# A change to a kernel

A Trainium2 kernel in raw Bass. Each change is traced through the code before it is run; then its result is given, and at the end why.

## The inputs

From the reference program:

~~~python
kernel_name = 'mk_adaln_ffn_d2_seqx_r4_c4c419'
~~~

The reference program's inputs, by name, type and shape:

~~~text
x: float32 [8, 512, 256]
cond_1024: float32 [8, 256]
L0_cond_Wz: float32 [512, 256]
L0_cond_bz: float32 [256]
L0_cond_Wr: float32 [512, 256]
L0_cond_br: float32 [256]
L0_cond_Wh: float32 [512, 256]
L0_cond_bh: float32 [256]
L0_cond_Wp: float32 [256, 256]
L0_cond_bp: float32 [256]
L0_ffn_w1: float32 [1024, 256]
L0_ffn_b1: float32 [1024]
L0_ffn_w2: float32 [256, 1024]
L0_ffn_b2: float32 [256]
L1_cond_weight: float32 [1, 256, 256, 1]
L1_ffn_qweights: int32 [6, 256, 256]
L1_ffn_scales: float32 [6, 256, 16]
L1_ffn_biases: float32 [6, 256]
L1_ffn_lora_a: float32 [6, 32, 256]
L1_ffn_lora_b: float32 [6, 256, 32]
L1_ffn_ln_gamma: float32 [3, 256]
L1_ffn_ln_beta: float32 [3, 256]
~~~

## The kernel

This version passes the check below. Parts that the changes do not touch are left out, as marked.

~~~python
import concourse.bass as bass
from concourse import mybir
from contextlib import ExitStack
FP32 = mybir.dt.float32
BF16 = mybir.dt.bfloat16
FP16 = mybir.dt.float16
INT32 = mybir.dt.int32
ALU = mybir.AluOpType
ACT = mybir.ActivationFunctionType
AX = mybir.AxisListType
P = 128
B, T, D = 8, 512, 256
H = 1024
K2 = D // P
BLK = 16
NBLK = T // BLK
TOK = BLK * B
CHUNK = 4
NPAIR = NBLK // 2
EXACT_STEPS = CHUNK
HC = H // P
R = 32
NL = 6
MAGIC = 12582912.0
GATE_R, GATE_Z, GATE_H, GATE_P = range(4)
def build_program(nc, xT, xrows, yT, Wg, bg, w1T, b1, w2T, b2, condT, qT, scT, mb, mbrow, la, lbT, gam, bet,
                  mixed, out):
    ctx = ExitStack()
    with ctx:
        def sb(name, shape, dt=FP32):
            return ctx.enter_context(nc.sbuf_tensor(name, shape, dt))
        def sem(name):
            return ctx.enter_context(nc.semaphore(name))
# ... lines 34 to 50 left out
        h_ring = sb("h_ring", [P, K2, 2 * BLK, B])
        h_hi = sb("h_hi", [P, K2, B], FP16)
        h_lo = sb("h_lo", [P, K2, B], FP16)
        hp_hi = sb("hp_hi", [P, K2, B], FP16)
        hp_lo = sb("hp_lo", [P, K2, B], FP16)
        hp32 = sb("hp32", [P, K2, B])
        h_half = sb("h_half", [P, K2, B])
        rh_hi = sb("rh_hi", [P, K2, B], FP16)
# ... lines 59 to 85 left out
        u, t2 = u_t2[:, 0:H], u_t2[:, H:2 * H]
        q2 = sb("q2", [P, H], BF16)
        q2T = sb("q2T", [P, HC, P], BF16)
        yo = sb("yo", [P, D])
# ... lines 90 to 123 left out
        banks = [ctx.enter_context(nc.psum_tensor(f"bank{i}", [P, 512], FP32)) for i in range(8)]
        setAB = [[banks[0], banks[1]], [banks[2], banks[3]]]
        setC = [banks[4], banks[5]]
        F = [banks[6], banks[7]]
        Fh = [b[:, :].bitcast(BF16) for b in F]
        def ps_gate(s, gate, m):
            b, t = s // BLK, s % BLK
            if gate == GATE_R:
                return setAB[b][m][:, t * B:(t + 1) * B]
            if gate == GATE_H:
                return setAB[b][m][:, TOK + t * B:TOK + (t + 1) * B]
            if gate == GATE_Z:
                return setC[b][:, m * TOK + t * B:m * TOK + (t + 1) * B]
            o = 2 * TOK + (m * (BLK // CHUNK) + t // CHUNK) * B
            return setC[b][:, o:o + B]
        def norm_bank(bt):
            return banks[3] if bt == 1 else banks[4 * (bt % 2) + 2]
        def low_bank(i):
            return F[0] if i == NL - 1 else F[i % 2]
        def ps_z(s):
            b, t = s // BLK, s % BLK
            return setC[b][:, 0:2 * TOK].rearrange("p (m c) -> p m c", m=2)[:, :, t * B:(t + 1) * B]
        def ps_p(s):
            b, q = s // BLK, (s % BLK) // CHUNK
            return setC[b][:, 2 * TOK:2 * TOK + 64].rearrange("p (m c) -> p m c", m=2)[:, :, q * B:(q + 1) * B]
        ld = {n: sem("ld_" + n) for n in
              ("wh", "wx", "y", "b", "w1", "w2", "b1", "mlpc", "cw", "q0", "q1", "row")}
        con = sem("con")
        ini = sem("ini")
        bias_ok = sem("bias_ok")
        parts_ok = sem("parts_ok")
        half0_ok = sem("half0_ok")
        wsum_ok, wsum_ps = sem("wsum_ok"), sem("wsum_ps")
        winv_ok, wround_ok = sem("winv_ok"), sem("wround_ok")
        wq_ok = sem("wq_ok")
        lora_ps, stage_read = sem("lora_ps"), sem("stage_read")
        row_sum, row_ok = sem("row_sum"), sem("row_ok")
        cn_in, cn_ps, cn_add, cn_pow = (sem("cn_in"), sem("cn_ps"), sem("cn_add"), sem("cn_pow"))
        r_ps, z_ps, h_ps, p_ps = sem("r_ps"), sem("z_ps"), sem("h_ps"), sem("p_ps")
        tr_ok, tz_ok, cand_ok = sem("tr_ok"), sem("tz_ok"), sem("cand_ok")
        php_ok, p32_ok, half_ok = sem("php_ok"), sem("p32_ok"), sem("half_ok")
        rhh_ok, rh32_ok, rhl_ok = sem("rhh_ok"), sem("rh32_ok"), sem("rhl_ok")
        zc_ok = sem("zc_ok")
        hh_ok, h32_ok, hl_ok, pl_ok = sem("hh_ok"), sem("h32_ok"), sem("hl_ok"), sem("pl_ok")
        x_in = [sem(f"x_in{i}") for i in range(2)]
        x_used = sem("x_used")
        fs = {n: sem("f_" + n) for n in
              ("T1", "sq1", "mx1", "st1", "t1", "q1", "TQ1", "EV1", "mm1", "u", "g", "sq2", "mx2",
               "st2", "t2", "q2", "TQ2", "EV2d", "EV2a", "mm2", "y", "o", "chain")}
        f_x = [sem(f"x_rows{i}") for i in range(2)]
        f_st = [sem(f"x1_stored{i}") for i in range(2)]
# ... lines 175 to 184 left out
        def _(sp):
            for gt in range(4):
                sp.dma_start(brow[:, gt, :], bg[gt].rearrange("(a n) -> a n", a=1)).then_inc(ld["b"], 16)
            xv = xT.rearrange("(k p) n -> p k n", p=P)
            def load_block(n, par):
                sp.dma_start(x_blk[:, par, :, :], xv[:, :, bass.ds(n * TOK, TOK)]).then_inc(x_in[par], 16)
            load_block(0, 0)
            for gt in range(3):
                sp.dma_start(wx32[:, :, gt, :], Wg[gt][0:D, :].rearrange("(k p) n -> p k n", p=P)).then_inc(ld["wx"], 16)
            sp.dma_start(y_feat[:, :, :], yT.rearrange("(k p) n -> p k n", p=P)).then_inc(ld["y"], 16)
            for gt in range(4):
                src = Wg[gt] if gt == GATE_P else Wg[gt][D:2 * D, :]
                sp.dma_start(wh32[:, :, gt, :], src.rearrange("(k p) n -> p k n", p=P)).then_inc(ld["wh"], 16)
            sp.dma_start(wstage[0].rearrange("p (k n) -> p k n", k=K2), w1T.rearrange("(k p) n -> p k n", p=P)).then_inc(ld["w1"], 16)
            sp.dma_start(wstage[1].rearrange("p (k n) -> p k n", k=HC), w2T.rearrange("(k p) n -> p k n", p=P)).then_inc(ld["w2"], 16)
# ... lines 200 to 207 left out
            for i in range(NL):
                s = i % 2
                if i >= 2:
                    sp.wait_ge(stage_read, i - 1)
                lsem = ld["q0"] if s == 0 else ld["q1"]
                sp.dma_start(qstage[s], qT[i].rearrange("(k p) n -> p k n", p=P)).then_inc(lsem, 16)
                for k in range(K2):
# ... lines 215 to 218 left out
            def load_x(n, par):
                sp.dma_start(xt[:, par, :], xrows[bass.ds(n * TOK, TOK), :]).then_inc(f_x[par], 16)
            def store_x1(n, par):
                sp.wait_ge(fs["o"], n + 1)
                sp.dma_start(mixed[bass.ds(n * TOK, TOK), :], xo[:, par, :]).then_inc(f_st[par], 16)
            load_x(0, 0)
            load_x(1, 1)
# ... lines 226 to 228 left out
            def rows(j, par):
                store_x1(2 * j + par, par)
                sp.wait_ge(f_st[par], 16 * j + 16)
                load_x(2 * j + 2 + par, par)
# ... lines 233 to 242 left out
            def load_x1(b, s, k, done):
                sp.dma_start(x1[:, s, k, :].rearrange("p (q d) -> p q d", q=2), mv[b, k]).then_inc(done, 16)
# ... lines 245 to 262 left out
        def _(pool):
# ... lines 264 to 305 left out
            def stats(n, layer, width):
# ... lines 307 to 331 left out
                pool.tensor_scalar(to_int[:, layer:layer + 1], c[3], 127.0, c[1], ALU.mult,
                                   ALU.mult).then_inc(fs["st2"] if layer else fs["st1"], 1)
            with pool.Fori(0, NBLK) as n:
                stats(n, 0, D)
# ... lines 336 to 345 left out
        def _(pe):
            def mm(o, l, r, start=False):
                return pe.matmul(o, l, r, start=start, stop=True, skip_group_check=True)
            def fill_bias(b, which, start=True):
                if which < 2:
                    m = which
                    mm(setAB[b][m][:, 0:TOK], bpart[:, GATE_R, m * P:(m + 1) * P], ones_bf[:, :], start=start)
                    mm(setAB[b][m][:, TOK:2 * TOK], bpart[:, GATE_H, m * P:(m + 1) * P], ones_bf[:, :])
                else:
                    for m in range(2):
                        mm(setC[b][:, m * TOK:(m + 1) * TOK], bpart[:, GATE_Z, m * P:(m + 1) * P], ones_bf[:, :],
                           start=start and m == 0)
                        mm(setC[b][:, 2 * TOK + 32 * m:2 * TOK + 32 * m + 32], bpart[:, GATE_P, m * P:(m + 1) * P],
                           ones_bf[:, 0:32])
            def fill_x(b, i, start=False):
                gt, m, k = [GATE_R, GATE_H, GATE_Z][i // 4], (i // 2) % 2, i % 2
                o = {GATE_R: setAB[b][m][:, 0:TOK], GATE_H: setAB[b][m][:, TOK:2 * TOK],
                     GATE_Z: setC[b][:, m * TOK:(m + 1) * TOK]}[gt]
                l = mm(o, wx32[:, k, gt, m * P:(m + 1) * P], x_blk[:, b, k, :], start=start)
                if i == 11:
                    l.then_inc(x_used, 1)
            def if_prev(s, n):
                if not isinstance(n, int) or n > 0:
                    pe.wait_ge(s, n)
            def f_T1(n, hs):
                if_prev(fs["EV2a"], n)
                pe.wait_ge(h32_ok, BLK * n + BLK)
                for k in range(K2):
                    l = pe.transpose(F[1][:, k * P:(k + 1) * P],
                                     h_ring[:, k, hs:hs + BLK, :].rearrange("p t b -> p (t b)"), ident32[:, :])
                l.then_inc(fs["T1"], 1)
            def f_TQ1(n):
                pe.wait_ge(fs["q1"], n + 1)
                if_prev(fs["y"], n)
                for k in range(K2):
                    l = pe.transpose(Fh[0][:, k * P:(k + 1) * P], q1[:, k * P:(k + 1) * P], ident_bf[:, :])
                l.then_inc(fs["TQ1"], 1)
            def f_mm1(n, i):
                c, k = i // 2, i % 2
                if i == 0:
                    pe.wait_ge(fs["EV1"], n + 1)
                    if isinstance(n, int) and n == 0:
                        pe.wait_ge(wq_ok, 2)
                    pe.wait_ge(fs["t1"], n + 1)
                if c >= 2 and k == 0:
                    pe.wait_ge(fs["u"], 4 * n + c - 1)
                l = mm(F[(c + 1) % 2][:, 0:D], q1T[:, k, :], w1q[:, k, c * D:(c + 1) * D], start=(k == 0))
                if k == 1:
                    l.then_inc(fs["mm1"], 1)
            def f_TQ2(n, h):
                half, c = h // 4, h % 4
                if c == 0:
                    pe.wait_ge(fs["q2"], 2 * n + half + 1)
                if h == 0:
                    pe.wait_ge(fs["u"], 4 * n + 4)
                l = pe.transpose(Fh[half][:, c * P:(c + 1) * P], q2[:, h * P:(h + 1) * P], ident_bf[:, :])
                if c == 3:
                    l.then_inc(fs["TQ2"], 1)
            def f_mm2(n, h):
                if h == 0 and isinstance(n, int) and n == 0:
                    pe.wait_ge(wq_ok, 4)
                if h == 0:
                    pe.wait_ge(fs["EV2d"], n + 1)
                if h == 4:
                    pe.wait_ge(fs["EV2a"], n + 1)
                l = mm(F[0][:, 0:D], q2T[:, h, :], w2q[:, h, :], start=(h == 0))
                if h == HC - 1:
                    l.then_inc(fs["mm2"], 1)
# ... lines 414 to 417 left out
            def ffn(n, slot, hs):
                if slot == 0:
                    f_T1(n, hs)
                elif slot == 4:
                    f_TQ1(n)
                for i in MM1.get(slot, ()):
                    f_mm1(n, i)
                for h in TQ2.get(slot, ()):
                    f_TQ2(n, h)
            def ffn_after_p(n, slot):
                for i in MM1_AFTER_P.get(slot, ()):
                    f_mm1(n, i)
                for h in MM2_AFTER_P.get(slot, ()):
                    f_mm2(n, h)
            def ffn_end(n, slot):
                for h in MM2_NEXT.get(slot, ()):
                    f_mm2(n, h)
            HI, LO = 0, 1
            def gate32(s, gt, m, src):
                for k in range(K2):
                    l = mm(ps_gate(s, gt, m), wh32[:, k, gt, m * P:(m + 1) * P], src[:, k])
                return l
            def part(s, gt, m, k, src, which):
                for w in range(3 if which == HI else 2):
                    l = mm(ps_gate(s, gt, m), wpart[w][:, k, gt, m * P:(m + 1) * P], src[:, k, :])
                return l
            def step(j, s, exact):
                t2 = 64 * j + 2 * s
                t1_ = 32 * j + s
                q = 8 * j + s // CHUNK
                first = isinstance(j, int) and j == 0 and s == 0
                after_p = s % CHUNK == 0 and not first
                if exact:
                    if first:
                        src = y_feat
                    elif after_p:
                        pe.wait_ge(p32_ok, q)
                        src = hp32
                    else:
                        pe.wait_ge(h32_ok, t1_)
                        src = h_ring[:, :, s - 1, :]
                    for m in range(2):
                        gate32(s, GATE_R, m, src).then_inc(r_ps, 1)
                    gate32(s, GATE_Z, 0, src)
                    gate32(s, GATE_Z, 1, src).then_inc(z_ps, 1)
                    pe.wait_ge(rh32_ok, t2 + 2)
                    for m in range(2):
                        gate32(s, GATE_H, m, rh32).then_inc(h_ps, 1)
                    return
                hi, lo = (hp_hi, hp_lo) if after_p else (h_hi, h_lo)
                if after_p:
                    pe.wait_ge(php_ok, q)
                for k in range(K2):
                    if not after_p:
                        pe.wait_ge(hh_ok, t2 - 1 + k)
                    for m in range(2):
                        part(s, GATE_R, m, k, hi, HI)
                if not after_p:
                    part(s, GATE_Z, 0, 0, hi, HI)
                pe.wait_ge(pl_ok if after_p else hl_ok, q if after_p else t1_)
                for m in range(2):
                    for k in range(K2):
                        l = part(s, GATE_R, m, k, lo, LO)
                    l.then_inc(r_ps, 1)
                if after_p:
                    part(s, GATE_Z, 0, 0, hi, HI)
                part(s, GATE_Z, 0, 1, hi, HI)
                for k in range(K2):
                    part(s, GATE_Z, 1, k, hi, HI)
                for m in range(2):
                    for k in range(K2):
                        l = part(s, GATE_Z, m, k, lo, LO)
                l.then_inc(z_ps, 1)
                for k in range(K2):
                    pe.wait_ge(rhh_ok, t2 + 1 + k)
                    for m in range(2):
                        if k == 0 and m == 1:
                            pe.wait_ge(tr_ok, t2 + 2)
                        part(s, GATE_H, m, k, rh_hi, HI)
                for k in range(K2):
                    pe.wait_ge(rhl_ok, t2 + 1 + k)
                    for m in range(2):
                        l = part(s, GATE_H, m, k, rh_lo, LO)
                        if k == 1:
                            l.then_inc(h_ps, 1)
            def propagate(j, s, exact):
                t2 = 64 * j + 2 * s
                if exact:
                    pe.wait_ge(h32_ok, 32 * j + s + 1)
                    for m in range(2):
                        l = gate32(s, GATE_P, m, h_ring[:, :, s, :])
                else:
                    for k in range(K2):
                        pe.wait_ge(hh_ok, t2 + 1 + k)
                        for m in range(2):
                            part(s, GATE_P, m, k, h_hi, HI)
                    pe.wait_ge(hl_ok, 32 * j + s + 1)
                    for m in range(2):
                        for k in range(K2):
                            l = part(s, GATE_P, m, k, h_lo, LO)
                l.then_inc(p_ps, 1)
            X_SLOTS = {3: 0, 4: 1, 5: 2, 7: 3, 8: 4, 9: 5, 10: 6, 11: 7, 12: 9, 14: 10, 15: 11}
            X_AFTER_P = {11: 8}
            LOW_RANK = {4: 0, 5: 0, 7: 1, 8: 1, 9: 2, 10: 2, 12: 3, 13: 3, 14: 4, 15: 4, 17: 5, 18: 5}
            def low_rank(i, k):
                if k == 0:
                    pe.wait_ge(ld[f"q{i % 2}"], 16 * 5 * (i // 2 + 1))
                    if i >= 2:
                        pe.wait_ge(stage_read, i if i == NL - 1 else i - 1)
                l = mm(low_bank(i)[:, k * D:(k + 1) * D], lstage[i % 2][:, 0, k * P:(k + 1) * P],
                       lstage[i % 2][:, 1, :], start=(k == 0))
                if k == 1:
                    l.then_inc(lora_ps, 1)
            def init_piece(s):
                if s == 2:
                    pe.wait_ge(wsum_ok, 4)
# ... lines 534 to 549 left out
            def iteration(j, peeled):
                for s in range(2 * BLK):
                    b, slot = s // BLK, s % BLK
                    exact = peeled and s < EXACT_STEPS
                    if peeled and s == EXACT_STEPS:
                        pe.wait_ge(parts_ok, 1)
                    step(j, s, exact)
                    with_ffn = not peeled or b == 1
                    n = 2 * j + b - 1
                    if not peeled:
                        ffn_end(n - 1, slot)
                    if slot == 2:
                        fill_bias(1 - b, 0)
                        fill_bias(1 - b, 1)
                    if slot == 3:
                        pe.wait_ge(x_in[1 - b], 16 * (j + 1 + b))
                    if slot == 14:
                        fill_x(1 - b, X_SLOTS[slot])
                    if with_ffn:
                        ffn(n, slot, (1 - b) * BLK)
                    if peeled:
                        init_piece(s)
                    if slot in X_SLOTS and slot != 14:
                        fill_x(1 - b, X_SLOTS[slot])
                    if s % CHUNK == CHUNK - 1:
                        propagate(j, s, exact)
                        if slot == 3:
                            if s > 3 or not peeled:
                                pe.wait_ge(p32_ok, 8 * j + 4 * b)
                            fill_bias(1 - b, 2)
                        if slot in X_AFTER_P:
                            fill_x(1 - b, X_AFTER_P[slot])
                        if with_ffn:
                            ffn_after_p(n, slot)
            pe.wait_ge(ld["wx"], 16 * 3)
            pe.wait_ge(x_in[0], 16)
            for i in range(12):
                fill_x(0, i, start=i in (0, 2, 8))
            pe.wait_ge(con, 11)
            pe.wait_ge(bias_ok, 1)
            for which in range(3):
                fill_bias(0, which, start=False)
            pe.wait_ge(ld["wh"], 16 * 4)
            pe.wait_ge(ld["y"], 16)
# ... lines 594 to 596 left out
            def Y(a, i):
                return banks[4 * a + i]
            def X(a, i):
                return banks[4 * a + 2 + i]
            def norms(bt):
                for k in range(K2):
                    l = mm(norm_bank(bt)[:, k * P:(k + 1) * P], ones32[:, :], cinv_diag[:, bt, k, :], start=(k == 0))
                l.then_inc(nps[bt % 2], 1)
            def mix_part(bt, k):
# ... lines 606 to 610 left out
                if k == 0 and bt < 4:
                    pe.wait_ge(m_early[xs], 16)
                else:
                    pe.wait_ge(m_x[xs], 32 * (bt // 4) + 16)
                for m in range(2):
# ... lines 616 to 621 left out
            def mix(bt):
                if bt > 1:
                    mix_part(bt, 0)
                mix_part(bt, 1)
            for slot in range(BLK):
                ffn_end(NBLK - 2, slot)
                ffn(NBLK - 1, slot, BLK)
                ffn_after_p(NBLK - 1, slot)
                if slot == 0:
# ... lines 631 to 637 left out
            def linear1(a, pr, blk):
                if blk == 0:
                    pe.wait_ge(hm_ok[a], 2 * pr + 2)
                else:
                    pe.wait_ge(h2[a], 6 * pr + 2 * blk)
                for c in range(4):
                    o = Y(a, c // 2)[:, (c % 2) * D:(c % 2 + 1) * D]
                    mm(o, ones_bf[:, :], mpart[:, blk, :], start=(c % 2 == 0))
                    for k in range(K2):
                        l = mm(o, hm[:, a, k, c * P:(c + 1) * P], wm[:, 2 * blk, k, :])
                    if c % 2:
                        l.then_inc(l1_ps[a], 1)
            def turn(a, pr, blk):
                if blk == 0:
                    pe.wait_ge(cwn_ok[a], pr + 1)
                for c in range(4):
                    if c < 2:
                        pe.wait_ge(yn_ok[a], 2 * (3 * pr + blk) + c + 1)
                    else:
                        pe.wait_ge(yn_act[a], 2 * (3 * pr + blk) + c - 1)
                    for m in range(2):
                        l = pe.transpose(X(a, m)[:, c * P:(c + 1) * P], yn[:, a, c, m * P:(m + 1) * P], ident32[:, :])
                        if c == 3:
                            l.then_inc(tps[a], 1)
# ... lines 662 to 679 left out
            for pr in range(B // 2):
                for blk in range(3):
                    if blk == 0:
# ... lines 683 to 686 left out
                        mix(2 * pr + 1)
                    else:
                        linear1(0, pr, blk)
                        linear2(1, pr, blk - 1)
# ... lines 691 to 696 left out
        def _(act):
            GELU = [(7, 0), (7, 1), (8, 0), (9, 0)]
            SQ2 = [(8, 1), (9, 1), (10, 0), (10, 1)]
            T2 = [(12, 0), (12, 1), (13, 0), (13, 1)]
            def ffn(n, slot, pos):
                at = (slot, pos)
                if at == (0, 1):
                    act.wait_ge(fs["T1"], n + 1)
                    act.activation(t1[:, :], F[1][:, 0:D], ACT.Square, accum_out=f_ss1[:, 0:1]).then_inc(fs["sq1"], 1)
                elif at == (3, 0):
                    act.wait_ge(fs["st1"], n + 1)
                    act.activation(t1[:, :], F[1][:, 0:D], ACT.Copy, bias=MAGIC,
                                   scale=to_int[:, 0:1]).then_inc(fs["t1"], 1)
                elif at in GELU:
                    c = GELU.index(at)
                    act.wait_ge(fs["u"], 4 * n + c + 1)
                    act.activation(u[:, c * D:(c + 1) * D], u[:, c * D:(c + 1) * D], ACT.Gelu).then_inc(fs["g"], 1)
                elif at in SQ2:
                    c = SQ2.index(at)
                    act.wait_ge(fs["g"], 4 * n + c + 1)
                    act.activation(t2[:, c * D:(c + 1) * D], u[:, c * D:(c + 1) * D], ACT.Square,
                                   accum_out=f_ss2[:, c:c + 1]).then_inc(fs["sq2"], 1)
                elif at in T2:
                    c = T2.index(at)
                    act.wait_ge(fs["st2"], n + 1)
                    act.activation(t2[:, c * D:(c + 1) * D], u[:, c * D:(c + 1) * D], ACT.Copy, bias=MAGIC,
                                   scale=to_int[:, 1:2]).then_inc(fs["t2"], 1)
                elif at == (15, 1):
                    act.wait_ge(fs["TQ2"], 2 * n + 2)
                    act.activation(q2T[:, 4:8, :], Fh[1][:, 0:4 * P].rearrange("p (c t) -> p c t", c=4),
                                   ACT.Copy).then_inc(fs["EV2a"], 1)
            def init_piece(s, pos):
                if s < 2:
                    layer, cols = s, slice(pos * H, (pos + 1) * H)
                    act.wait_ge(ld["w1" if layer == 0 else "w2"], 16)
                    if layer:
                        act.wait_ge(wsum_ok, pos + 1)
                    act.activation(wjunk[:, cols], wstage[layer][:, cols], ACT.Abs,
                                   accum_out=wabs[:, layer, pos:pos + 1]).then_inc(wsum_ok, 1)
                elif s == 2 and pos == 0:
                    act.wait_ge(ld["row"], 16)
                    for l in range(3):
                        act.activation(mrem[:, l, :], mrow[:, l, :], ACT.Copy,
                                       accum_out=mmean[:, l:l + 1]).then_inc(row_sum, 1)
            def iteration(j, peeled):
                for s in range(2 * BLK):
                    t2_, t1_, q = 64 * j + 2 * s, 32 * j + s, 8 * j + s // CHUNK
                    b, slot = s // BLK, s % BLK
                    with_ffn = not peeled or b == 1
                    for m in range(2):
                        act.wait_ge(r_ps, t2_ + m + 1)
                        act.activation(tr[:, m, :], ps_gate(s, GATE_R, m), ACT.Tanh, scale=0.5).then_inc(tr_ok, 1)
                    act.wait_ge(z_ps, t1_ + 1)
                    act.activation(tz[:, :, :], ps_z(s), ACT.Tanh, scale=0.5).then_inc(tz_ok, 1)
                    if with_ffn:
                        ffn(2 * j + b - 1, slot, 0)
                    else:
                        init_piece(s, 0)
                    for m in range(2):
                        act.wait_ge(h_ps, t2_ + m + 1)
                        act.activation(cand[:, m, :], ps_gate(s, GATE_H, m), ACT.Tanh).then_inc(cand_ok, 1)
                    if s % CHUNK == CHUNK - 1:
                        act.wait_ge(p_ps, q + 1)
                        act.activation(hp_hi[:, :, :], ps_p(s), ACT.Tanh).then_inc(php_ok, 1)
                        act.activation(hp32[:, :, :], ps_p(s), ACT.Tanh).then_inc(p32_ok, 1)
                        act.wait_ge(p32_ok, q + 1)
                        act.activation(h_half[:, :, :], hp32[:, :, :], ACT.Copy, scale=0.5).then_inc(half_ok, 1)
                    else:
                        act.wait_ge(h32_ok, t1_ + 1)
                        act.activation(h_half[:, :, :], h_ring[:, :, s, :], ACT.Copy, scale=0.5).then_inc(half_ok, 1)
                    if with_ffn:
                        ffn(2 * j + b - 1, slot, 1)
                    else:
                        init_piece(s, 1)
            act.wait_ge(ld["y"], 16)
            act.activation(h_half[:, :, :], y_feat[:, :, :], ACT.Copy, scale=0.5).then_inc(half0_ok, 1)
            iteration(0, True)
            with act.Fori(1, NPAIR) as j:
                iteration(j, False)
            for slot in range(BLK):
                for pos in range(2):
                    ffn(NBLK - 1, slot, pos)
            def copy_mix(bt):
                a, pr = bt % 2, bt // 2
                for m in range(2):
                    act.wait_ge(cps[a], 2 * pr + m + 1)
                    act.activation(hm[:, a, m, :], banks[4 * a + m][:, :], ACT.Copy).then_inc(hm_ok[a], 1)
            def squares(a, pr, blk):
                n = 3 * pr + blk
                for c in range(4):
                    if c % 2 == 0:
                        act.wait_ge(l1_ps[a], 2 * n + c // 2 + 1)
                    act.activation(yn[:, a, c, :], banks[4 * a + c // 2][:, (c % 2) * D:(c % 2 + 1) * D],
                                   ACT.Square, accum_out=mss[:, a, c:c + 1]).then_inc(sq_ok[a], 1)
            def normalise(a, pr, blk):
                n = 3 * pr + blk
                act.wait_ge(rs_ok[a], n + 1)
                for c in range(2, 4):
                    act.activation(yn[:, a, c, :], banks[4 * a + 1][:, (c - 2) * D:(c - 1) * D], ACT.Copy,
                                   scale=mrs[:, a, c:c + 1]).then_inc(yn_act[a], 1)
            def gelus(a, pr, blk):
                n = 3 * pr + blk
                for m in range(2):
                    act.wait_ge(tps[a], 2 * n + m + 1)
                    act.activation(g[:, a, m, :], banks[4 * a + 2 + m][:, :], ACT.Gelu,
                                   bias=betc[:, blk, m:m + 1], scale=gamc[:, blk, m:m + 1]).then_inc(g_ok[a], 1)
# ... lines 803 to 817 left out
        def _(dve):
            n_links = [0]
            def link(ins):
                n_links[0] += 1
                ins.then_inc(ini, 1)
                dve.wait_ge(ini, n_links[0])
            dve.wait_ge(ld["b"], 64)
            dve.wait_ge(con, 11)
            link(dve.tensor_copy(bpart[0:1, :, :], brow[:, :, :]))
            link(dve.tensor_tensor(brem[:, :, :], brow[:, :, :], bpart[0:1, :, :], ALU.subtract))
            link(dve.tensor_copy(btmp[:, :, :], brem[:, :, :]))
            link(dve.tensor_tensor(brow[:, :, :], brem[:, :, :], btmp[:, :, :], ALU.subtract))
            link(dve.tensor_copy(bpart[32:33, :, :], btmp[:, :, :]))
            dve.tensor_copy(bpart[64:65, :, :], brow[:, :, :]).then_inc(bias_ok, 1)
            def split(k, i):
# ... lines 833 to 836 left out
                elif i == 1:
                    l = dve.tensor_tensor(wrem[0], wh32[:, k], wpart[0][:, k], ALU.subtract)
                elif i == 2:
                    l = dve.tensor_copy(wpart[1][:, k], wrem[0])
                elif i == 3:
                    l = dve.tensor_tensor(wrem[1], wrem[0], wpart[1][:, k], ALU.subtract)
                else:
                    l = dve.tensor_copy(wpart[2][:, k], wrem[1])
                link(l)
                if k == 1 and i == 4:
                    dve.tensor_copy(btmp[:, 0, 0:1], btmp[:, 0, 0:1]).then_inc(parts_ok, 1)
            def ffn_scale(layer):
                dve.wait_ge(wsum_ps, layer + 1)
                link(dve.tensor_scalar(wmean[:, layer:layer + 1], F[layer][:, 0:1], 1.0 / (D * H), 1e-5,
                                       ALU.mult, ALU.max))
                dve.tensor_scalar(wdeq[:, layer:layer + 1], wmean[:, layer:layer + 1], 1.0 / 127.0, None, ALU.mult)
                dve.reciprocal(winv[:, layer:layer + 1], wmean[:, layer:layer + 1]).then_inc(winv_ok, 1)
            def ternary(layer, half, piece):
                cols = slice(half * H, (half + 1) * H)
                if piece == 0:
                    if half == 0:
                        dve.wait_ge(wround_ok, layer + 1)
                    link(dve.tensor_scalar(wstage[layer][:, cols], wstage[layer][:, cols], -MAGIC, 1.0, ALU.add, ALU.min))
                else:
                    wq = (w1q, w2q)[layer][:, :, :].rearrange("p k n -> p (k n)")
                    dve.tensor_scalar(wq[:, cols], wstage[layer][:, cols], -1.0, None, ALU.max).then_inc(wq_ok, 1)
            def mix_diagonal(bt):
                if bt == 0:
                    dve.wait_ge(cn_pow, 1)
                for k in range(K2):
                    l = dve.tensor_scalar(cinv_diag[:, bt, k, :], ident32[:, :], cinv[:, k * B + bt:k * B + bt + 1],
                                          None, ALU.mult)
                if bt == B - 1:
                    link(l)
            def layer(i, piece):
# ... lines 872 to 885 left out
                elif piece == 4:
                    link(dve.tensor_scalar(wcol[:, :], wcol[:, :], 1.0 / D, None, ALU.mult))
                    dve.tensor_scalar(wm[:, i, 0, :], wm[:, i, 0, :], wcol[:, 0:1], None, ALU.subtract)
                else:
                    link(dve.tensor_scalar(wm[:, i, 1, :], wm[:, i, 1, :], wcol[:, 1:2], None, ALU.subtract))
            SPLIT = {(0, 0): ((0, 0), (0, 1)), (0, 1): ((0, 2), (0, 3)), (1, 0): ((0, 4), (1, 0)),
                     (1, 1): ((1, 1), (1, 2)), (2, 0): ((1, 3), (1, 4))}
            TERNARY = {(3, 0): ((0, 0, 0), (0, 1, 0)), (3, 1): ((0, 0, 1), (0, 1, 1)), (19, 1): ((1, 0, 0),),
                       (21, 1): ((1, 1, 0),), (26, 1): ((1, 0, 1),), (27, 1): ((1, 1, 1),)}
            DIAGONAL = [(21, 0), (22, 0), (27, 0), (28, 0), (28, 1), (30, 1), (31, 0), (31, 1)]
            LAYERS = {(4, 0): (0, 0), (4, 1): (0, 1), (5, 1): (0, 2), (6, 1): (0, 3), (7, 0): (0, 4), (8, 0): (0, 5),
# ... lines 897 to 901 left out
            def init_piece(s, pos):
# ... lines 903 to 907 left out
                elif (s, pos) == (3, 1):
                    dve.wait_ge(cn_ps, 1)
                    dve.tensor_scalar(cnorm[:, :], F[0][:, 0:K2 * B], 1e-8, None, ALU.add).then_inc(cn_add, 1)
                for t in TERNARY.get((s, pos), ()):
                    ternary(*t)
# ... lines 913 to 916 left out
            U = [(6, 1), (7, 0), (7, 1), (8, 1)]
            MX2 = [(8, 0), (9, 0), (9, 1), (10, 0)]
            Q2 = [(13, 0), (14, 0)]
            def ffn(n, slot, pos):
                at = (slot, pos)
                if at == (1, 0):
                    dve.wait_ge(fs["sq1"], n + 1)
                    dve.tensor_reduce(f_mx1[:, 0:1], F[1][:, 0:D], AX.X, ALU.max,
                                      apply_absolute_value=True).then_inc(fs["mx1"], 1)
                elif at == (3, 1):
                    dve.wait_ge(fs["t1"], n + 1)
                    dve.tensor_scalar(q1[:, :], t1[:, :], -MAGIC, None, ALU.add).then_inc(fs["q1"], 1)
                elif at == (4, 1):
                    dve.wait_ge(fs["TQ1"], n + 1)
                    dve.tensor_copy(q1T[:, :, :], Fh[0][:, 0:2 * P].rearrange("p (c t) -> p c t", c=2)).then_inc(fs["EV1"], 1)
                elif at in U:
                    c = U.index(at)
                    dve.wait_ge(fs["mm1"], 4 * n + c + 1)
                    dve.scalar_tensor_tensor(u[:, c * D:(c + 1) * D], F[(c + 1) % 2][:, 0:D], from_int[:, 0:1],
                                             b1_all[:, c * D:(c + 1) * D], ALU.mult, ALU.add).then_inc(fs["u"], 1)
                elif at in MX2:
                    c = MX2.index(at)
                    dve.wait_ge(fs["g"], 4 * n + c + 1)
                    dve.tensor_reduce(f_mx2[:, c:c + 1], u[:, c * D:(c + 1) * D], AX.X, ALU.max,
                                      apply_absolute_value=True).then_inc(fs["mx2"], 1)
                elif at in Q2:
                    c = Q2.index(at)
                    dve.wait_ge(fs["t2"], 4 * n + 2 * c + 2)
                    dve.tensor_scalar(q2[:, 2 * c * D:2 * (c + 1) * D], t2[:, 2 * c * D:2 * (c + 1) * D], -MAGIC, None,
                                      ALU.add).then_inc(fs["q2"], 1)
                elif at == (13, 1):
                    dve.wait_ge(fs["TQ2"], 2 * n + 1)
                    dve.tensor_copy(q2T[:, 0:4, :], Fh[0][:, 0:4 * P].rearrange("p (c t) -> p c t", c=4)).then_inc(fs["EV2d"], 1)
            def ffn_end(n, half, par, piece):
                if piece == 0:
                    dve.wait_ge(fs["mm2"], n + 1)
                    dve.scalar_tensor_tensor(yo[:, :], F[0][:, 0:D], from_int[:, 1:2], b2_all[:, :], ALU.mult,
                                             ALU.add).then_inc(fs["y"], 1)
                else:
                    dve.wait_ge(fs["y"], n + 1)
                    dve.wait_ge(f_x[par], 16 * half + 16)
                    dve.tensor_tensor(xo[:, par, :], yo[:, :], xt[:, par, :], ALU.add).then_inc(fs["o"], 1)
            rh_reg = [dve.alloc_register(f"rh_count{m}") for m in range(2)]
            zc_reg = [dve.alloc_register(f"zc_count{m}") for m in range(2)]
            def early(counts, regs, peeled):
                if peeled:
                    return counts
                for reg, count in zip(regs, counts):
                    dve.reg_mov(reg, count)
                return [dve.snap(reg) for reg in regs]
            def iteration(j, peeled):
                for s in range(2 * BLK):
                    t3_, t2_, t1_, q = 96 * j + 3 * s, 64 * j + 2 * s, 32 * j + s, 8 * j + s // CHUNK
                    b, slot = s // BLK, s % BLK
                    first = peeled and s == 0
                    with_ffn = not peeled or b == 1
                    nf = 2 * j + b - 1
                    dve.wait_ge(half0_ok, 1) if first else dve.wait_ge(half_ok, t1_)
                    rh_counts = early([t2_ + m + 1 for m in range(2)], rh_reg, peeled)
                    for m in range(2):
                        dve.wait_ge(tr_ok, t2_ + m + 1)
                        dve.scalar_tensor_tensor(rh_hi[:, m, :], tr[:, m, :], 1.0, h_half[:, m, :], ALU.add,
                                                 ALU.mult).then_inc(rhh_ok, 1)
                        dve.scalar_tensor_tensor(rh32[:, m, :], tr[:, m, :], 1.0, h_half[:, m, :], ALU.add,
                                                 ALU.mult).then_inc(rh32_ok, 1)
                    for m in range(2):
                        dve.wait_ge(rh32_ok, rh_counts[m])
                        dve.tensor_tensor(rh_lo[:, m, :], rh32[:, m, :], rh_hi[:, m, :], ALU.subtract).then_inc(rhl_ok, 1)
                    dve.wait_ge(tz_ok, t1_ + 1)
                    dve.scalar_tensor_tensor(keep[:, :, :], tz[:, :, :], 1.0, h_half[:, :, :], ALU.subtract,
                                             ALU.mult).then_inc(zc_ok, 1)
                    if with_ffn:
                        ffn(nf, slot, 0)
                    if peeled:
                        init_piece(s, 0)
                    if slot == 4 and not peeled:
                        ffn_end(nf - 1, j - 1, b, 1)
                    if slot == 0 and (not peeled):
                        dve.wait_ge(fs["T1"], 2 * j + b - 1)
                    zc_counts = early([t3_ + m + 2 for m in range(2)], zc_reg, peeled)
                    for m in range(2):
                        dve.wait_ge(cand_ok, t2_ + m + 1)
                        dve.scalar_tensor_tensor(zc[:, m, :], tz[:, m, :], 1.0, cand[:, m, :], ALU.add,
                                                 ALU.mult).then_inc(zc_ok, 1)
                    for m in range(2):
                        dve.wait_ge(zc_ok, zc_counts[m])
                        dve.scalar_tensor_tensor(h_hi[:, m, :], zc[:, m, :], 0.5, keep[:, m, :], ALU.mult,
                                                 ALU.subtract).then_inc(hh_ok, 1)
                    dve.scalar_tensor_tensor(h_ring[:, :, s, :], zc[:, :, :], 0.5, keep[:, :, :], ALU.mult,
                                             ALU.subtract).then_inc(h32_ok, 1)
                    dve.wait_ge(h32_ok, t1_ + 1)
                    dve.tensor_tensor(h_lo[:, :, :], h_ring[:, :, s, :], h_hi[:, :, :], ALU.subtract).then_inc(hl_ok, 1)
                    if s % CHUNK == CHUNK - 1:
                        dve.wait_ge(p32_ok, q + 1)
                        dve.tensor_tensor(hp_lo[:, :, :], hp32[:, :, :], hp_hi[:, :, :], ALU.subtract).then_inc(pl_ok, 1)
                    if with_ffn:
                        ffn(nf, slot, 1)
                    if peeled:
                        init_piece(s, 1)
                    if slot == 3 and not peeled:
                        ffn_end(nf - 1, j - 1, b, 0)
            iteration(0, True)
            dve.wait_ge(ld["b1"], 32)
            with dve.Fori(1, NPAIR) as j:
                iteration(j, False)
            def mix_weights(bt):
                a = bt % 2
                for k in range(K2):
                    l = dve.tensor_scalar(cwb[:, a, k, :], cw[:, k, :], y_feat[:, k, bt:bt + 1], None, ALU.mult)
                link(l)
                dve.wait_ge(nps[a], bt // 2 + 1)
                for k in range(K2):
                    l = dve.tensor_tensor(cwn[:, a, k, :], cwb[:, a, k, :], norm_bank(bt)[:, 0:D], ALU.mult)
                l.then_inc(cwn_ok[a], 1)
            for slot in range(BLK):
                for pos in range(2):
                    ffn(NBLK - 1, slot, pos)
# ... lines 1034 to 1041 left out
            def normalise(a, pr, blk):
                dve.wait_ge(rs_ok[a], 3 * pr + blk + 1)
                for c in range(2):
                    dve.tensor_scalar(yn[:, a, c, :], banks[4 * a][:, c * D:(c + 1) * D],
                                      mrs[:, a, c:c + 1], None, ALU.mult).then_inc(yn_ok[a], 1)
            def residual(a, pr, blk, m):
                bt = 2 * pr + a
                dve.wait_ge(l2_ps[a], 2 * (3 * pr + blk) + m + 1)
                o = res[bt][:, m, :] if blk == 2 else hm[:, a, m, :]
                dve.scalar_tensor_tensor(o, banks[4 * a + m][:, :], mbc[:, 2 * blk + 1, m:m + 1], hm[:, a, m, :],
                                         ALU.add, ALU.add).then_inc(h2[a], 1)
            def next_mix(bt):
                if bt < B:
                    mix_weights(bt)
            dve.wait_ge(ld["mlpc"], 48)
            for pr in range(B // 2):
                for blk in range(3):
                    if blk == 0:
# ... lines 1060 to 1063 left out
                        normalise(0, pr, blk)
                    else:
                        residual(1, pr, blk - 1, 0)
                        normalise(0, pr, blk)
# ... lines 1068 to 1075 left out
def kernel(x, cond_1024, L0_cond_Wz, L0_cond_bz, L0_cond_Wr, L0_cond_br, L0_cond_Wh, L0_cond_bh,
# ... lines 1077 to 1083 left out
    def columns(v):
        return c(np.asarray(v).reshape(-1, K2, P).transpose(2, 0, 1))
    x = np.asarray(x)
    ins = dict(
# ... lines 1088 to 1095 left out
        scT=c(np.asarray(L1_ffn_scales).transpose(0, 2, 1)),
        mb=columns(L1_ffn_biases), mbrow=c(np.asarray(L1_ffn_biases)[None, 0::2, :]),
        la=c(L1_ffn_lora_a), lbT=c(np.asarray(L1_ffn_lora_b).transpose(0, 2, 1)),
        gam=columns(L1_ffn_ln_gamma), bet=columns(L1_ffn_ln_beta),
    )
    nc = bacc.Bacc("TRN2", target_bir_lowering=False, num_devices=1)
    t = {n: nc.dram_tensor("in_" + n, a.shape, mybir.dt.from_np(a.dtype), kind="ExternalInput").ap()
         for n, a in ins.items()}
    mixed = nc.dram_tensor("mixed", (T * B, D), FP32, kind="Internal").ap()
    out = nc.dram_tensor("out", (B, D, T), FP32, kind="ExternalOutput").ap()
# ... lines 1106 to 1112 left out
~~~

## The check

Each version is built for the chip and then run in the instruction-level simulator with its race detector on. The run must end, and the outputs must be finite and agree with the reference within bounds. A version can fail by a data race, a semaphore race, a deadlock, NaN or inf, wrong values, a read of memory that it has not written, or a refusal by the build. The simulator fills memory that was never written with NaN and refuses most reads of bytes that still belong to an earlier tile.

## Change 1, to the kernel above

~~~diff
--- before.py
+++ after.py
@@ -143,9 +143,6 @@
         def ps_z(s):
             b, t = s // BLK, s % BLK
             return setC[b][:, 0:2 * TOK].rearrange("p (m c) -> p m c", m=2)[:, :, t * B:(t + 1) * B]
-        def ps_p(s):
-            b, q = s // BLK, (s % BLK) // CHUNK
-            return setC[b][:, 2 * TOK:2 * TOK + 64].rearrange("p (m c) -> p m c", m=2)[:, :, q * B:(q + 1) * B]
         ld = {n: sem("ld_" + n) for n in
               ("wh", "wx", "y", "b", "w1", "w2", "b1", "mlpc", "cw", "q0", "q1", "row")}
         con = sem("con")
@@ -437,21 +434,21 @@
                 for k in range(K2):
                     l = mm(ps_gate(s, gt, m), wh32[:, k, gt, m * P:(m + 1) * P], src[:, k])
                 return l
-            def part(s, gt, m, k, src, which):
-                for w in range(3 if which == HI else 2):
+            def part(s, gt, m, k, src, which, parts=None):
+                for w in parts or range(3 if which == HI else 2):
                     l = mm(ps_gate(s, gt, m), wpart[w][:, k, gt, m * P:(m + 1) * P], src[:, k, :])
                 return l
             def step(j, s, exact):
                 t2 = 64 * j + 2 * s
                 t1_ = 32 * j + s
-                q = 8 * j + s // CHUNK
+                q2 = 16 * j + 2 * (s // CHUNK)
                 first = isinstance(j, int) and j == 0 and s == 0
                 after_p = s % CHUNK == 0 and not first
                 if exact:
                     if first:
                         src = y_feat
                     elif after_p:
-                        pe.wait_ge(p32_ok, q)
+                        pe.wait_ge(p32_ok, q2)
                         src = hp32
                     else:
                         pe.wait_ge(h32_ok, t1_)
@@ -465,22 +462,29 @@
                         gate32(s, GATE_H, m, rh32).then_inc(h_ps, 1)
                     return
                 hi, lo = (hp_hi, hp_lo) if after_p else (h_hi, h_lo)
+                for k in range(K2):
+                    if after_p:
+                        pe.wait_ge(php_ok, q2 - 1 + k)
+                    else:
+                        pe.wait_ge(hh_ok, t2 - 1 + k)
+                    for m in range(2):
+                        part(s, GATE_R, m, k, hi, HI)
                 if after_p:
-                    pe.wait_ge(php_ok, q)
-                for k in range(K2):
-                    if not after_p:
-                        pe.wait_ge(hh_ok, t2 - 1 + k)
-                    for m in range(2):
-                        part(s, GATE_R, m, k, hi, HI)
-                if not after_p:
+                    for k in range(K2):
+                        pe.wait_ge(pl_ok, q2 - 1 + k)
+                        for m in range(2):
+                            l = part(s, GATE_R, m, k, lo, LO)
+                            if k == 1:
+                                l.then_inc(r_ps, 1)
                     part(s, GATE_Z, 0, 0, hi, HI)
-                pe.wait_ge(pl_ok if after_p else hl_ok, q if after_p else t1_)
-                for m in range(2):
-                    for k in range(K2):
-                        l = part(s, GATE_R, m, k, lo, LO)
-                    l.then_inc(r_ps, 1)
-                if after_p:
-                    part(s, GATE_Z, 0, 0, hi, HI)
+                else:
+                    part(s, GATE_Z, 0, 0, hi, HI, (0, 1))
+                    pe.wait_ge(hl_ok, t1_)
+                    for m in range(2):
+                        for k in range(K2):
+                            l = part(s, GATE_R, m, k, lo, LO)
+                        l.then_inc(r_ps, 1)
+                    part(s, GATE_Z, 0, 0, hi, HI, (2,))
                 part(s, GATE_Z, 0, 1, hi, HI)
                 for k in range(K2):
                     part(s, GATE_Z, 1, k, hi, HI)
@@ -505,7 +509,7 @@
                 if exact:
                     pe.wait_ge(h32_ok, 32 * j + s + 1)
                     for m in range(2):
-                        l = gate32(s, GATE_P, m, h_ring[:, :, s, :])
+                        gate32(s, GATE_P, m, h_ring[:, :, s, :]).then_inc(p_ps, 1)
                 else:
                     for k in range(K2):
                         pe.wait_ge(hh_ok, t2 + 1 + k)
@@ -515,7 +519,7 @@
                     for m in range(2):
                         for k in range(K2):
                             l = part(s, GATE_P, m, k, h_lo, LO)
-                l.then_inc(p_ps, 1)
+                        l.then_inc(p_ps, 1)
             X_SLOTS = {3: 0, 4: 1, 5: 2, 7: 3, 8: 4, 9: 5, 10: 6, 11: 7, 12: 9, 14: 10, 15: 11}
             X_AFTER_P = {11: 8}
             LOW_RANK = {4: 0, 5: 0, 7: 1, 8: 1, 9: 2, 10: 2, 12: 3, 13: 3, 14: 4, 15: 4, 17: 5, 18: 5}
@@ -575,7 +579,7 @@
                         propagate(j, s, exact)
                         if slot == 3:
                             if s > 3 or not peeled:
-                                pe.wait_ge(p32_ok, 8 * j + 4 * b)
+                                pe.wait_ge(p32_ok, 16 * j + 8 * b)
                             fill_bias(1 - b, 2)
                         if slot in X_AFTER_P:
                             fill_x(1 - b, X_AFTER_P[slot])
@@ -740,7 +744,7 @@
                                        accum_out=mmean[:, l:l + 1]).then_inc(row_sum, 1)
             def iteration(j, peeled):
                 for s in range(2 * BLK):
-                    t2_, t1_, q = 64 * j + 2 * s, 32 * j + s, 8 * j + s // CHUNK
+                    t2_, t1_, q2 = 64 * j + 2 * s, 32 * j + s, 16 * j + 2 * (s // CHUNK)
                     b, slot = s // BLK, s % BLK
                     with_ffn = not peeled or b == 1
                     for m in range(2):
@@ -756,10 +760,11 @@
                         act.wait_ge(h_ps, t2_ + m + 1)
                         act.activation(cand[:, m, :], ps_gate(s, GATE_H, m), ACT.Tanh).then_inc(cand_ok, 1)
                     if s % CHUNK == CHUNK - 1:
-                        act.wait_ge(p_ps, q + 1)
-                        act.activation(hp_hi[:, :, :], ps_p(s), ACT.Tanh).then_inc(php_ok, 1)
-                        act.activation(hp32[:, :, :], ps_p(s), ACT.Tanh).then_inc(p32_ok, 1)
-                        act.wait_ge(p32_ok, q + 1)
+                        for m in range(2):
+                            act.wait_ge(p_ps, q2 + m + 1)
+                            act.activation(hp_hi[:, m, :], ps_gate(s, GATE_P, m), ACT.Tanh).then_inc(php_ok, 1)
+                            act.activation(hp32[:, m, :], ps_gate(s, GATE_P, m), ACT.Tanh).then_inc(p32_ok, 1)
+                        act.wait_ge(p32_ok, q2 + 2)
                         act.activation(h_half[:, :, :], hp32[:, :, :], ACT.Copy, scale=0.5).then_inc(half_ok, 1)
                     else:
                         act.wait_ge(h32_ok, t1_ + 1)
@@ -958,21 +963,19 @@
                     dve.tensor_tensor(xo[:, par, :], yo[:, :], xt[:, par, :], ALU.add).then_inc(fs["o"], 1)
             rh_reg = [dve.alloc_register(f"rh_count{m}") for m in range(2)]
             zc_reg = [dve.alloc_register(f"zc_count{m}") for m in range(2)]
-            def early(counts, regs, peeled):
-                if peeled:
-                    return counts
+            def early(counts, regs):
                 for reg, count in zip(regs, counts):
                     dve.reg_mov(reg, count)
                 return [dve.snap(reg) for reg in regs]
             def iteration(j, peeled):
                 for s in range(2 * BLK):
-                    t3_, t2_, t1_, q = 96 * j + 3 * s, 64 * j + 2 * s, 32 * j + s, 8 * j + s // CHUNK
+                    t3_, t2_, t1_, q2 = 96 * j + 3 * s, 64 * j + 2 * s, 32 * j + s, 16 * j + 2 * (s // CHUNK)
                     b, slot = s // BLK, s % BLK
                     first = peeled and s == 0
                     with_ffn = not peeled or b == 1
                     nf = 2 * j + b - 1
                     dve.wait_ge(half0_ok, 1) if first else dve.wait_ge(half_ok, t1_)
-                    rh_counts = early([t2_ + m + 1 for m in range(2)], rh_reg, peeled)
+                    rh_counts = early([t2_ + m + 1 for m in range(2)], rh_reg)
                     for m in range(2):
                         dve.wait_ge(tr_ok, t2_ + m + 1)
                         dve.scalar_tensor_tensor(rh_hi[:, m, :], tr[:, m, :], 1.0, h_half[:, m, :], ALU.add,
@@ -993,7 +996,7 @@
                         ffn_end(nf - 1, j - 1, b, 1)
                     if slot == 0 and (not peeled):
                         dve.wait_ge(fs["T1"], 2 * j + b - 1)
-                    zc_counts = early([t3_ + m + 2 for m in range(2)], zc_reg, peeled)
+                    zc_counts = early([t3_ + m + 2 for m in range(2)], zc_reg)
                     for m in range(2):
                         dve.wait_ge(cand_ok, t2_ + m + 1)
                         dve.scalar_tensor_tensor(zc[:, m, :], tz[:, m, :], 1.0, cand[:, m, :], ALU.add,
@@ -1007,8 +1010,9 @@
                     dve.wait_ge(h32_ok, t1_ + 1)
                     dve.tensor_tensor(h_lo[:, :, :], h_ring[:, :, s, :], h_hi[:, :, :], ALU.subtract).then_inc(hl_ok, 1)
                     if s % CHUNK == CHUNK - 1:
-                        dve.wait_ge(p32_ok, q + 1)
-                        dve.tensor_tensor(hp_lo[:, :, :], hp32[:, :, :], hp_hi[:, :, :], ALU.subtract).then_inc(pl_ok, 1)
+                        for m in range(2):
+                            dve.wait_ge(p32_ok, q2 + m + 1)
+                            dve.tensor_tensor(hp_lo[:, m, :], hp32[:, m, :], hp_hi[:, m, :], ALU.subtract).then_inc(pl_ok, 1)
                     if with_ffn:
                         ffn(nf, slot, 1)
                     if peeled:
~~~

### Trace

1. Hunks in order.
- `ps_p` goes, the view of both m halves of `setC[b]`.
- PE `part` gains `parts`, which picks the `wpart` indices. `step` counts with `q2 = 16 * j + 2 * (s // CHUNK)`, and its exact arm waits `p32_ok` on `q2`.
- PE non-exact arm: per-k waits on `php_ok` and `pl_ok` after a propagate. R lo runs k outside, m inside. Otherwise Z(0,0) hi is split into parts (0,1) before the `hl_ok` wait and (2,) after R lo.
- PE `propagate`: `p_ps` rises once per m, in both arms. The slot-3 wait is `p32_ok >= 16j+8b`.
- ACT: per m, waits `p_ps`, writes `hp_hi[:, m]` and `hp32[:, m]` from `ps_gate(s, GATE_P, m)`, then waits `q2 + 2` before `h_half`.
- DVE: `early` always uses registers. `hp_lo` is made per m, two `pl_ok` increments.

2. Do the names clash? `q2` is also an SBUF tensor. The new integer is local to PE `step`, ACT `iteration` and DVE `iteration`. `f_TQ2(n, h)` and DVE `ffn` are separate functions that resolve `q2` in the outer scope. Nothing inside the three changed functions uses the tensor, so the tensor is still found where it is needed.

3. Do the counts agree? Each chunk now adds 2 to `p_ps`, `php_ok`, `p32_ok` and `pl_ok`.
- s=3, j=0: q2=0. ACT waits `p_ps` 1, then 2. `p32_ok` reaches 2, and `h_half` waits for 2.
- DVE waits `p32_ok` 1, 2 and raises `pl_ok` to 2.
- s=4: q2=2. PE waits `php_ok` 1, 2 and `pl_ok` 1, 2.
- s=15: q2=6. ACT waits 7, 8. Step 16 has q2=8 and waits 7, 8.
- j=1, s=0: q2=16, after eight chunks of two. It waits 15, 16, which match.
- Last trip j=15, s=31: q2=254, waits 255, 256.
- The slot-3 wait, b=1, j=0: 8, all four chunks of block 0. At j=1, b=0 it is 16.

`half_ok` still gets one increment a step. Printed waits on these semaphores are all converted. Lines left out could hold others; nothing is guessed of them.

4. Is the split Z(0,0) complete? `(0, 1)` and `(2,)` together are `range(3)`. Both tuples are truthy, so `parts or range(...)` keeps them. The default None gives the old range. Z accumulates with start=False, so reordering the sum changes only rounding. Early Z writes `setC[b]` at a step that is not after_p. The last ACT reader of that bank is then `tz` of step s-1, and `hh_ok` of s-1 follows the DVE's `tz_ok` wait. The bank is free.

5. In the after_p arm, is R's bank safe? R writes `setAB[b][0]` and `[1]`. ACT's last read there is `cand` of s-1, complete before `hh_ok`, which `propagate` waits on. With k outside, m=0 gets its last lo write at k=1, then its increment. The following m=1 writes go to the other bank. ACT may therefore read `tr` for m=0 while PE writes `setAB[b][1]`. Then Z writes `setC[b]` only after `pl_ok >= q2`. DVE raised that after `p32_ok >= q2`, so ACT's reads of P in `setC[b]` have ended. Early R runs on `php_ok` alone, but it does not touch `setC`. This closes by `pe.wait_ge(pl_ok, q2 - 1 + k)`.

6. Are the hp halves ordered? DVE `hp_lo` m=0 waits `p32_ok >= q2+1`, and the ACT order is hp_hi[0], hp32[0], hp_hi[1], hp32[1] on a strict FIFO queue, so hp_hi[0] precedes. PE's `php_ok` q2-1 frees hi half 0, q2 half 1. For overwriting at the next chunk, ACT has waited `h_ps` of later steps, after PE's reads of hp_hi and hp_lo. DVE's read of hp32 for chunk q came before its later `cand_ok`-driven work that leads to the next `p_ps`. Ordered.

7. Does `early` in the peeled iteration work? `reg_mov(reg, 1)` then `snap` gives a value, used before the next rewrite. For s=0 the rh values are 1, 2 and zc values are 2, 3, as the integers were.

8. Which bank do the two P halves share? For GATE_P: `o = 2 * TOK + (m * (BLK // CHUNK) + t // CHUNK) * B`, `return setC[b][:, o:o + B]`. At s=3: t//CHUNK = 0, m=0 gives columns 256:264, m=1 gives 288:296. Both lie in `setC[0]` = `banks[4]`, all 128 partitions. R and H use `setAB[b][m]`, a bank per m, so a per-m release suits them; P has one bank for both.

9. What does PE do after the first increment? At s=3 (exact): `for m in range(2): gate32(s, GATE_P, m, h_ring[:, :, s, :]).then_inc(p_ps, 1)`. After m=0, `p_ps` is 1 and PE continues at once with two fp32 matmuls writing banks[4] columns 288:296. There is no wait between them. ACT holds `act.wait_ge(p_ps, q2 + m + 1)` = 1, so it starts `activation(hp_hi[:, 0, :], ps_gate(s, GATE_P, 0), ACT.Tanh)`, reading banks[4] columns 256:264. PE writes and ACT reads one bank over the same four quadrants.

10. Could something else order them? ACT must have finished `cand` of step 3, which happened before `h32_ok` 4, on which PE's propagate waits. So ACT is normally already standing at `p_ps >= 1`. Its next wait, `p_ps >= 2`, comes only after both m=0 activations. PE has no wait on `php_ok` or `p32_ok` before m=1. No chain exists in either direction. Disjoint columns do not help: the Trainium skill's PSUM page says that a TensorE write with a ScalarE read on one bank × quadrant collides even at disjoint columns, and must be guarded by bank.

11. Does the non-exact arm repeat it? At s=7, lo m=0 with k=0,1 raises `p_ps` to 3, then four more matmuls (two k, two parts) write m=1 in banks[4]. ACT reads m=0 meanwhile. In block 1 it is banks[5], s=19 onward, and so every chunk of every trip. The removed form raised `p_ps` once, after both m, which held ACT off until PE had left the bank. The other places take care of this: `pe.wait_ge(tr_ok, t2 + 2)` comes before H m=1 goes into the bank that ACT reads for `tr`.

12. Weighing. Counts, names and after_p waits close. The open fault is the early `p_ps` release: `setC[b]` (banks[4], in block 1 banks[5]) is read by ACT and written by PE with no order, first at s=3 of the peeled iteration and at every chunk after. The bytes differ, so values would probably stay right if nothing watched banks; a bank-conflict check stops it first. The forecast is a PSUM bank conflict between the m=1 propagate matmuls and ACT's m=0 Tanh read.

Verdict before the run: it fails with a data race (chance of passing: 7 in 100).

### Result

The version failed with a data race.

~~~text
PsumBankConflict: PSUM bank conflict (core 0): Activation READ(bank4) and the earlier PE WRITE(bank4) both use PSUM bank 4, partitions 0-31, and nothing orders them: the earlier instruction is PE instruction #85 and engine Activation is only synchronized with PE instructions through #83.
Prior Instruction I-451 :  PE Matmult out=[dt.float32@bank4_set+288:[[512, 128], [1, 8]]] in=[dt.float32@h_ring_set+280:[[512, 128], [1, 8]], dt.float32@wh32_set+1920:[[2048, 128], [1, 128]]] start_tensor_calc=False stop_tensor_calc=True tile_size=(128, 128) tile_position=(0, 0)  update:S[p_ps]++1
Current Instruction I-6415 : ACT Activation wait:S[p_ps]>=1 out=[dt.float16@hp_hi_set:[[16, 128], [1, 8]]] in=[dt.float32@bank4_set+256:[[512, 128], [1, 8]], 0, 1, 0] func=ActivationFunctionType.Tanh  update:S[php_ok]++1
~~~

## Trying a fix

Steps 8 to 10 found this fault. ACT's I-6415 waits `p_ps` >= 1 and reads bank 4 at +256, while PE's I-451 writes bank 4 at +288 and raises `p_ps` only on completion. ACT has to wait for the chunk's second increment before either half.

~~~diff
--- before.py
+++ after.py
@@ -761,6 +761,6 @@
                         act.activation(cand[:, m, :], ps_gate(s, GATE_H, m), ACT.Tanh).then_inc(cand_ok, 1)
                     if s % CHUNK == CHUNK - 1:
+                        act.wait_ge(p_ps, q2 + 2)
                         for m in range(2):
-                            act.wait_ge(p_ps, q2 + m + 1)
                             act.activation(hp_hi[:, m, :], ps_gate(s, GATE_P, m), ACT.Tanh).then_inc(php_ok, 1)
                             act.activation(hp32[:, m, :], ps_gate(s, GATE_P, m), ACT.Tanh).then_inc(p32_ok, 1)
~~~

With `p_ps` at `q2 + 2`, both P groups have left the bank before ACT reads, in the exact and split arms alike. The count is reached by increments PE already makes, so no deadlock is added. PE's next writes to that bank follow `pl_ok` of both halves, hence all four reads. What remains is a fault hidden behind this one, such as the register counts now used in the peeled iteration; the printed order shows none. Chance of passing: 88 in 100.

The patched version passed the check.

The run confirms that the conflict is gone; the patched version was not run on a chip. The patch cures the fault, since neither half is read until PE's last P matmul of the chunk is complete. It gives up the overlap of ACT's m=0 Tanh with the m=1 matmuls, and PE's first increment now releases nothing by itself. The per-half writes, counts and `hp_lo` stay. No run tested those hunks alone.

## Why change 1 failed

The deciding rule is in the Trainium skill's PSUM page: two engines on one bank × quadrant need ordering, even at disjoint columns. Before the change these lines were protected by one `p_ps` increment after both m halves, for which ACT waited before any read of P.

A chip would be exposed too (not run): that page reports a hardware error and mostly wrong read data when the accesses overlap.

The trace in hindsight. The forecast before the run was right. Steps 8 to 10 decided it.

Step 5 is false in "complete before `hh_ok`, which `propagate` waits on": before s=4 the propagate is exact and waits `h32_ok` instead. Its "ACT's last read there is `cand` of s-1" is also false at s=16, where R goes to `setAB[1]` and `cand` of s=15 read `setAB[0]`, and at s=0 of every later trip, where the two are swapped. Neither touches the finding.

Step 12 says that values "would probably stay right if nothing watched banks". That does not hold for a chip: by the same page, colliding reads mostly get wrong data even where the columns are disjoint.

Step 4 speaks of "reordering the sum", but the split reorders nothing: parts 0, 1 and 2 of Z(0,0) still go to `setC[b]` in that order, with only R matmuls to other banks between them.

The patched version keeps the split Z parts, the registers of `early` in the peeled iteration and the per-half `hp_lo`, so its pass agrees with steps 4, 6 and 7 on the outcome; no run tested any of them alone. Step 3 left the omitted lines open, and the patched version passed with all the doubled counts in place.

To carry over. When one completion increment after matmuls into PSUM is split into one per half, check whether the halves share a bank and a 32-partition quadrant. If they do, disjoint columns do not help: the other engine's read of one half and the matmuls into the other half must be ordered, either by holding the reader until the last of those matmuls or by holding those matmuls until the read is done.
